# A change to a kernel

A Trainium2 kernel in raw Bass. Each change is traced through the code before it is run; then its result is given, and at the end why.

## The inputs

From the reference program:

~~~python
kernel_name = 'mk_cond_seq_d1_seqx_r2_4bd396'
~~~

The reference program's inputs, by name, type and shape:

~~~text
x: float32 [8, 1024, 512]
cond_1024: float32 [8, 512]
L0_cond_Wqkv: float32 [512, 1536]
L0_cond_Wproj: float32 [512, 512]
L0_cond_bproj: float32 [512]
L0_cond_W1: float32 [512, 2048]
L0_cond_b1: float32 [2048]
L0_cond_W2: float32 [2048, 512]
L0_cond_b2: float32 [512]
L0_cond_g1: float32 [512]
L0_cond_be1: float32 [512]
L0_cond_g2: float32 [512]
L0_cond_be2: float32 [512]
L0_cond_Wada: float32 [512, 3072]
L0_cond_bada: float32 [3072]
~~~

## The kernel

This version passes the check below. Parts that the changes do not touch are left out, as marked.

~~~python
from contextlib import ExitStack
import concourse.bass as bass
from concourse import mybir
ALU = mybir.AluOpType
ACT = mybir.ActivationFunctionType
AX_X = mybir.AxisListType.X
F32 = mybir.dt.float32
F32R = mybir.dt.float32r
P = 128
EPS = 1e-5
MASKED = -1e30
LOWEST = -3e38
GH = 4
HALF = 512
QUART = 256
NCH = 20
SLOTS = NCH // 2
BODY_STEPS = 2 * NCH
BODY_SLOTS = 2 * SLOTS
ERING = 8
SRING = 2
XB = 512
# ... lines 23 to 25 left out
A_NV, A_NQK = 4, 8
A_ITEMS = A_NV + A_NQK
# ... lines 28 to 31 left out
HIGH = (1, 0)
LOW = (0, 1)
QK_RING = 4
# ... lines 35 to 40 left out
MAX_AT = {1: (1, 3), 3: (1, 4), 5: (1, 5), 7: (1, 6), 9: (1, 7), 11: (1, 8)} | {15: (2, 0), 17: (2, 1), 19: (2, 2)}
MAX_FIRST_AT = dict(enumerate([(1, n) for n in range(6)])) | {7: (1, 6), 9: (1, 7), 11: (1, 8)}
JOIN_AT, MAX_TURN_AT = 12, 13
PLACE_AT = {15: (1, 1), 1: (0, 0)}
# ... lines 45 to 50 stand in the diff
OUT_LAG = 3
ATT_AT, ATT_SPLIT_AT, BASE_AT = 0, 1, 4
INVERT_AT = {5: 0, 9: 1, 14: 2, 15: 3}
PROJECT_AT = (5, 6)
# ... lines 55 to 61 left out
def score_chunks():
    out = []
    for quarter in reversed(range(4)):
        for kt in range(2 * quarter + 2):
            q0 = max(QUART * quarter, P * kt)
            out.append((quarter, kt, q0, QUART * (quarter + 1) - q0))
# ... lines 68 to 79 left out
NMX = len(MAXES)
MASKED_PIECES = [n for n, (_, diag) in enumerate(MAXES) if diag is not None]
def placed(chunks):
    return [(*chunk, sum(c[3] for c in chunks[:n])) for n, chunk in enumerate(chunks)]
# ... lines 84 to 92 stand in the diff
    for n, shares in enumerate(A_SHARES):
        if s < len(shares):
            return n, sum(shares[:s]), sum(shares[:s + 1])
        s -= len(shares)
# ... lines 97 to 100 left out
def max_at(u, h):
    if isinstance(u, int) and u == 0 and h == 0:
        return MAX_FIRST_AT | {r: piece for r, piece in MAX_AT.items() if piece[0] == 2}
    return MAX_AT
def wait(eng, sem, value):
    if isinstance(value, int) and value <= 0:
        return
    eng.wait_ge(sem, value)
def build(nc, x, cond, Wqkv, Wproj, bproj, W1, b1, W2, b2, g1, be1, g2, be2, Wada, bada, out):
    B, T, D = x.shape
    H, HD = 16, 32
# ... lines 112 to 114 left out
    ROWS = B * T
    QK3 = 3 * D
    SCALE = float(HD) ** -0.5
    IPB = H // GH
    NIT = B * IPB
    NU = NIT // 2
# ... lines 121 to 123 left out
    KTN = T // P
    assert NIT == NA == 32 and NXB == NU == 16 and KT == 4 and NR == 2 and T == 1024 and IPB == 4
    x_rows = x.rearrange("b t d -> (b t) d")
    out_rows = out.rearrange("b t d -> (b t) d")
    qk_dram = nc.dram_tensor("qk_split", (2, IPB, P, 2, ROWS), F32, kind="Internal").ap()
    v_dram = nc.dram_tensor("values", (ROWS, D), F32, kind="Internal").ap()
    o_dram = nc.dram_tensor("attended", (D, ROWS), F32, kind="Internal").ap()
    s_dram = nc.dram_tensor("sums", (H, ROWS), F32, kind="Internal").ap()
    mod_dram = nc.dram_tensor("modulation", (6, B, D), F32, kind="Internal").ap()
    with ExitStack() as keep:
        sems = {}
        def sem(name):
            if name not in sems:
                sems[name] = keep.enter_context(nc.semaphore(name))
            return sems[name]
# ... lines 139 to 157 left out
        qk_hl = sb(att, "qk_hl", [P, QK_RING, 2, XB])
# ... lines 159 to 165 left out
        with nc.sbuf_tensor("wada", [P, 6, KT, D], F32) as wada:
# ... lines 167 to 169 left out
        es = sb(att, "es", [P, SRING, GH, QUART])
# ... lines 171 to 179 left out
        ones = sb(att, "ones", [P, HD])
        o_sb = sb(att, "o_sb", [P, 2, HALF])
# ... lines 182 to 186 left out
        psA = psum(att, "psA", [P, 2, HALF])
        psO = psA[:, 0, :]
# ... lines 189 to 220 left out
        k_loaded = [sem(f"k_loaded{p}") for p in range(4)]
        m_loaded = [sem(f"m_loaded{s}") for s in range(2)]
        max_loaded = [sem(f"max_loaded{s}") for s in range(2)]
        v_loaded = [sem(f"v_loaded{s}") for s in range(2)]
# ... lines 225 to 230 stand in the diff
        wp_v = Wproj.rearrange("(k p) d -> p k d", p=P)
        wq_v = Wqkv.rearrange("(k p) n -> p k n", p=P)
        wa_v = Wada.rearrange("(k p) n -> p k n", p=P)
        W2_PIECES = FT // 2
        def w2_piece(t, n):
            return t[:, 2 * n:2 * n + 2, :]
        def past(eng, name):
            eng.sem_inc(sem(f"past_{name}"), 1)
        def group(u, ahead):
            i = u * 2 + ahead
            return i // IPB, i % IPB
        def score_bank(s, hp, with_a):
            n = (2 * s + hp) % (2 if with_a else 3)
            return (psT[:, n, :] if n < 2 else psA[:, 1, :]).rearrange("p (h q) -> p h q", h=2)
        def normalised(ia):
            return xn_first if isinstance(ia, int) and ia <= AHEAD else xin[:]
        def modulated(ia, k):
            return normalised(ia).rearrange("p r (k c) -> p k r c", k=KT)[:, k]
        def ended(u, s, with_a, after_a):
            if s >= 0:
                return (u + AHEAD, item_ended(s)) if with_a and item_ended(s) is not None else None
            return (u - 1 + AHEAD, item_ended(s + BODY_STEPS)) if after_a and item_ended(s + BODY_STEPS) is not None \
                else None
# ... lines 254 to 257 left out
        def key_cols(kt, par):
            c = P * kt + (T if kt < 2 and par else 0)
# ... lines 260 to 262 left out
        def _(sp):
# ... lines 264 to 269 left out
            def load_x(ia, r):
                if r == 0:
                    if isinstance(ia, int) and ia <= AHEAD + 1:
                        wait(sp, sem("xn_ready"), ia)
                    else:
                        sp.wait_ge(sem("xm_lo"), ia * KT)
                    past(sp, "sp")
                sp.dma_start(xin[:, r], x_rows[bass.ds(ia * XB + r * P, P)]).then_inc(sem(f"x_loaded{r}"), 16)
# ... lines 278 to 284 left out
            def store_modulation(first, end):
                sp.wait_ge(sem("mod_ready"), end)
                past(sp, "sp")
                sp.dma_start(mod_dram[first:end].rearrange("n b d -> b n d"), mod[:, first:end])\
                  .then_inc(sem("mod_stored"), 16)
            def a_store(ia, n):
                m = n - A_NV
                sp.wait_ge(sem("a_lo_done"), ia * A_NLO + m + 1)
                past(sp, "sp")
                sp.dma_start(qk_dram[m // IPB, m % IPB, :, :, bass.ds(ia * XB, XB)],
                             qk_hl[:, m % QK_RING]).then_inc(qk_stored[m % QK_RING], 16)
# ... lines 296 to 307 stand in the diff
                    qk_dram[kind, bass.ds(hg, 1)].rearrange("a (j c) s r -> (a j) c s r", j=GH)
                src = src[:, :, :, bass.ds(b * T + QUART * p, QUART)]
                sp.dma_start(tile[0:2 * HD, :, cols].bitcast(F32), src.rearrange("j c s r -> (c s) j r"))\
                  .then_inc(done[p], 16)
                sp.dma_start(tile[2 * HD:3 * HD, :, cols].bitcast(F32),
                             src[:, :, HIGH[kind]].rearrange("j c r -> c j r")).then_inc(done[p], 16)
            def load_k(u, ahead, p):
                wait(sp, sem("scores_ready"),
                     u * (2 * BODY_STEPS) + (ahead - 1) * (2 * NCH) + (4 * (LAST_SLOT[p] + 1) if p else 0))
                past(sp, "sp")
                c = QUART * p if p or ahead % 2 == 0 else T
                load_rows(u, ahead, p, K, kst, slice(c, c + QUART), k_loaded)
            def load_q(u, ahead, p):
                wait(sp, sem("scores_ready"), u * (2 * BODY_STEPS) + (ahead - 1) * (2 * NCH) + 4 * (LAST_SLOT[p] + 1))
                past(sp, "sp")
                c = QUART * (p % 2)
                load_rows(u, ahead, p, Q, qst[:, p // 2], slice(c, c + QUART), q_loaded)
            def load_max(u, ahead):
                b, hg = group(u, ahead)
                for s in (hg,) if isinstance(u, int) else range(QK_RING):
                    sp.wait_ge(qk_stored[s], (b + 1) * (2 * A_NQK // QK_RING * 16))
                    past(sp, "sp")
                wait(sp, sem("max_formed"), u * (2 * NMX) + (ahead - 1) * NMX)
                past(sp, "sp")
                for tile, kind in ((kmx, K), (qmx, Q)):
                    src = qk_dram[kind, hg, :, HIGH[kind]] if isinstance(u, int) else \
                        qk_dram[kind, bass.ds(hg, 1), :, HIGH[kind]].rearrange("a p r -> (a p) r")
                    sp.dma_start(tile[:, ahead % 2, :].bitcast(F32), src[:, bass.ds(b * T, T)])\
                      .then_inc(max_loaded[ahead % 2], 16)
            def load_v(u, ahead):
                b, hg = group(u, ahead)
                for s in range(V_RING):
                    sp.wait_ge(v_stored[s], (b + 1) * (2 * A_NV // V_RING * 16))
                    past(sp, "sp")
                wait(sp, sem("pv_done"), u * BODY_SLOTS + (ahead - 1) * SLOTS)
                past(sp, "sp")
                src = v_dram[bass.ds(b * T, T)].rearrange("(k p) c -> p k c", p=P)
                sp.dma_start(vst[:, ahead % 2], src[:, :, bass.ds(hg * P, P)]).then_inc(v_loaded[ahead % 2], 16)
# ... lines 346 to 367 left out
            for n in range(A_NV, A_ITEMS):
                a_store(AHEAD - 1, n)
            def load_piece(u, q):
                n = (u - PIECE_BODY) * 4 + q
                sp.wait_ge(sem("a_formed"), NXB * A_ITEMS)
                if isinstance(u, int) and u == NU - 1:
                    src = wp_v[:, 2 * q:2 * q + 2]
                    dst = wa[:, n].rearrange("p (k d) -> p k d", k=2)
                else:
                    src = w1_v[:, bass.ds((u - PIECE_BODY) * 2 + q // 2, 1), q % 2].rearrange("p k f -> p (k f)")
                    dst = wa[:, bass.ds(n, 1)].rearrange("p a f -> p (a f)")
                sp.dma_start(dst, src).then_inc(sem(f"w1p_loaded{q}"), 16)
            def body(u, with_a, with_ln, after_a, pieces):
                last = isinstance(u, int) and u == NU - 1
                for s in range(BODY_STEPS):
                    h, r = divmod(s, NCH)
                    ends = last and h == 1
# ... lines 385 to 391 left out
                    if r == LOAD_MAX_AT and not last:
                        load_max(u, h + 2)
                    if r == LOAD_V_AT and not ends:
                        load_v(u, h + 1)
                    if r in O_STORE_AT:
                        back, n = O_STORE_AT[r]
                        if not (isinstance(u, int) and u == 0 and h < back):
                            o_store(u, h - back, n)
                    item = ended(u, s - A_STORE_LAG, with_a, after_a)
                    if item and item[1] >= A_NV:
                        a_store(*item)
                    if with_ln and s in LOAD_X_AT:
                        load_x(u + AHEAD + 1, LOAD_X_AT.index(s))
                    if s in (1, 2, 3, 4) and s - 1 < pieces:
                        load_piece(u, s - 1)
            body(0, True, True, False, 0)
            with sp.Fori(1, NU - AHEAD - 1) as u:
                body(u, True, True, True, 0)
            body(NU - AHEAD - 1, True, False, True, 0)
            body(NU - AHEAD, False, False, True, 4)
            body(NU - 2, False, False, False, 4)
# ... lines 413 to 420 stand in the diff
                sp.dma_start(oin[:, 0], o_dram.rearrange("(k p) r -> p k r", p=P)[:, :, rows])\
                  .then_inc(sem("o_loaded"), 16)
                s_v = s_dram.rearrange("(k j) r -> j k r", j=GH)
                for j in range(GH):
                    sp.dma_start(oin[HD * j:HD * (j + 1), 1], s_v[j, :, rows].partition_broadcast(HD))\
                      .then_inc(sem("o_loaded"), 16)
            def load_gate(dst, m, u, done):
                b = u // IPB
                src = mod_dram[m, b] if isinstance(u, int) else \
                    mod_dram[m, bass.ds(b, 1)].rearrange("a d -> (a d)")
                sp.dma_start(dst, src.partition_broadcast(P)).then_inc(done, 16)
            def load_x_gate(u):
                wait(sp, sem("x1_based"), u)
# ... lines 434 to 436 left out
                wait(sp, sem("turned2"), 2 * u)
                sp.dma_start(xc[:], x_rows[bass.ds(u * RA, RA)].rearrange("(r p) d -> p r d", p=P))\
                  .then_inc(sem("xc_loaded"), 16)
            def load_gate2(u, par):
                wait(sp, sem("y_added"), 2 * (u - 1) if not isinstance(u, int) or u > 0 else 0)
                load_gate(gate2[:, par], 5, u, sem("gate2_loaded"))
            def store_rows(u, par):
                sp.wait_ge(sem("y_added"), 2 * u + 2)
                sp.dma_start(out_rows[bass.ds(u * RA, RA)].rearrange("(r p) d -> p r d", p=P), x1[:, par])\
# ... lines 446 to 470 left out
        def _(pe):
            pe.wait_ge(sem("ident_ready"), 1)
            pe.wait_ge(sem("silu_ready"), 1)
            for k in range(KT):
                mm = pe.transpose(psA[:, 0, k * B:(k + 1) * B], csb[:, 3, k * P:(k + 1) * P], ident[0:B, 0:B])
            mm.then_inc(sem("cond_turned"), 1)
            pe.wait_ge(sem("cond_copied"), 1)
            def modulation(first, end):
                for n in range(first, end + 1):
                    if n < end:
                        pe.wait_ge(sem(f"wada_loaded{n}"), 16)
                        wait(pe, sem("mod_ready"), n - 1)
                        for k in range(KT):
                            mm = pe.matmul(psT[0:B, n % 2, :], sT[:, k, :], wada[:, n, k, :],
                                           start=(k == 0), stop=(k == KT - 1))
                        mm.then_inc(sem("mod_formed"), 1)
                    if n > first:
                        pe.wait_ge(sem("mod_ready"), n)
                        for k in range(KT):
                            c = ((n - 1) * KT + k) * B
                            mm = pe.transpose(psS[:, int(n > 2), c:c + B], mod[:, n - 1, k * P:(k + 1) * P], ident[0:B, 0:B])
                        mm.then_inc(sem("mod_turned"), 1)
            modulation(0, 2)
            def a_turn(ia, k, alone):
# ... lines 495 to 497 left out
                if not alone:
                    pe.wait_ge(sem("a_copied"), (ia - 1) * A_ITEMS + TURN_AFTER[k])
                elif ia > 0 and k == 0:
                    pe.wait_ge(sem("a_copied"), (ia - 1) * A_ITEMS + TURN_AFTER_ALONE[0])
# ... lines 502 to 505 left out
                for r in range(NXR):
                    mm = pe.transpose(psA[:, bank, r * P:(r + 1) * P], normalised(ia)[:, r, k * P:(k + 1) * P], ident[:])
                mm.then_inc(sem("a_turned"), 1)
            def a_item(ia, n, first, end, alone, turns):
                bank = item_bank(n, alone)
                if first == 0:
# ... lines 512 to 515 left out
                    elif alone and n == 1:
                        pe.wait_ge(sem("a_copied"), ia * A_ITEMS)
                    elif alone and n <= TURN_AFTER_ALONE[0]:
                        pe.wait_ge(sem("a_copied"), ia * A_ITEMS + n - 1)
                    elif turns and n in TURN_AFTER:
                        pe.wait_ge(sem("a_modulated"), (ia + 1) * A_TURNS + TURN_AFTER.index(n) + 1)
                    else:
                        pe.wait_ge(sem("a_copied"), ia * A_ITEMS + n)
                for q in range(first, end):
# ... lines 525 to 528 left out
                    if n < A_NV:
                        a, w = ((xm_h, wqkv_h), (xm_h, wqkv_l), (xm_l, wqkv_h))[q % 3]
                        mm = pe.matmul(psA[:, bank, :], a[:, k, n * P:(n + 1) * P], w[:, k, 2 * D:3 * D], **ends)
                    else:
                        m = n - A_NV
                        a, w = ((xm_h, wqkv_h), (xm_l, wqkv_h), (xm_h, wqkv_l))[q % 3]
                        mm = pe.matmul(psA[:, bank, :], w[:, k, m * P:(m + 1) * P], a[:, k, :], **ends)
                    if n == A_ITEMS - 1 and q % 3 == 2 and k < KT - 1:
                        mm.then_inc(sem("xm_freed"), 1)
                if end == A_MM and first < A_MM:
                    mm.then_inc(sem("a_formed"), 1)
            def max_item(u, ahead, n):
                i = u * 2 + ahead
                if n == 0:
                    pe.wait_ge(max_loaded[ahead % 2], (u + ahead // 2 + 1) * 32)
                    wait(pe, sem("m_turned"), i)
                wait(pe, sem("max_reduced"), i * NMX + n)
                for qt, part, k0, w, col in placed(MAXES[n][0]):
                    for h in range(GH):
                        rows = slice(HD * h, HD * (h + 1))
                        mm = pe.matmul(psS[:, h, col:col + w], qmx[rows, ahead % 2, qt * P:(qt + 1) * P],
                                       kmx[rows, ahead % 2, k0:k0 + w], start=True, stop=True,
                                       skip_group_check=True)
                mm.then_inc(sem("max_formed"), 1)
            def max_turn(u, ahead):
                pe.wait_ge(sem("max_joined"), u * 2 + ahead + 1)
                pe.transpose(psS[0:GH * KTN, 0, 0:P], mxc[:].rearrange("p s h t -> p (s h t)"), ident[:])\
                  .then_inc(sem("max_turned"), 1)
            def scores(u, s, hp, with_a):
                h, c = divmod(s, NCH)
                quarter, kt, q0, w = CHUNKS[c]
# ... lines 560 to 565 left out
                first = 2 * s + hp
                wait(pe, sem("exp_done"), u * (2 * BODY_STEPS) + (first - 1 if with_a or first < 3 else first - 2))
                bank = score_bank(s, hp, with_a)
                for d in range(2):
                    hd = 2 * hp + d
# ... lines 571 to 584 stand in the diff
                    u, t = u - 1, t + BODY_SLOTS
                h, i = divmod(t, SLOTS)
                it = u * 2 + h
                if i == 0:
                    pe.wait_ge(v_loaded[h], (u + 1) * 16)
                if CHUNKS[2 * i][1] == 0:
                    wait(pe, sem("o_copied"), it * 4 + 3 - CHUNKS[2 * i][0])
                if i in DIAG_SLOTS:
                    pe.wait_ge(sem("masked"), it * len(DIAG) + 2 * DIAG_SLOTS.index(i) + 2)
                else:
                    pe.wait_ge(sem("exp_done"), (u * BODY_STEPS + 2 * t + 2) * 2)
                past(pe, "pe")
                for d in range(2):
                    quarter, kt, q0, w = CHUNKS[2 * i + d]
                    c = q0 - QUART * quarter
                    for hd in range(GH):
# ... lines 601 to 616 stand in the diff
                    h, r = divmod(s, NCH)
                    ahead = u == 0 and s == 0
                    if ahead:
                        a_item(AHEAD, *item_at(0), False, with_ln)
                    for hp in range(2):
                        scores(u, s, hp, with_a)
                    if with_ln and s in TURN_AT[:-1]:
                        a_turn(u + AHEAD + 1, TURN_AT.index(s), False)
                    at = item_at(s) if with_a else None
# ... lines 626 to 628 left out
                    if r == MAX_TURN_AT and not (last and h == 1):
                        max_turn(u, h + 1)
                    if r in max_at(u, h):
                        d, n = max_at(u, h)[r]
# ... lines 633 to 642 stand in the diff
                        a_turn(u + AHEAD + 1, A_TURNS - 1, False)
            for k in range(A_TURNS):
                a_turn(0, k, True)
            for ia in range(AHEAD):
# ... lines 647 to 651 left out
                for n in range(A_ITEMS):
# ... lines 653 to 658 left out
                    if n in TURN_AFTER_ALONE:
                        a_turn(ia + 1, TURN_AFTER_ALONE.index(n), True)
# ... lines 661 to 663 left out
            body(0, True, True)
            for u in range(1, NU - AHEAD - 1):
                body(u, True, True)
            body(NU - AHEAD - 1, True, False)
# ... lines 668 to 673 stand in the diff
                n = 0
                for k in range(KT):
                    for a, w in ((a_h, wp_h), (a_h, wp_l), (a_l, wp_h)):
                        mm = pe.matmul(psP[:, r, :], a[:, par, k, r * P:(r + 1) * P], w[:, k, :],
                                       start=(n == 0), stop=(n == 3 * KT - 1))
                        n += 1
                mm.then_inc(sem("projected"), 1)
            def turn2(u):
                pe.wait_ge(sem("xn2_ready"), u + 1)
                for n in range(2):
                    for k in range(2):
                        for r in range(NR):
                            mm = pe.transpose(psP[:, n, k * RA + r * P:k * RA + (r + 1) * P],
                                              xc[:, r, (2 * n + k) * P:(2 * n + k + 1) * P], ident[:])
                    mm.then_inc(sem("turned2"), 1)
            def hidden(u, par, m):
                if m == 0:
                    pe.wait_ge(sem("rows_lo"), u + 1)
                wait(pe, sem("gelu_done"), u * FT + m - 3)
                n = 0
                for k in range(KT):
                    for w, a in ((w1_h, a_h), (w1_h, a_l), (w1_l, a_h)):
                        mm = pe.matmul(psH[:, m % 4, 0:RA], w[:, k, m * P:(m + 1) * P], a[:, par, k, :],
                                       start=(n == 0), stop=(n == 3 * KT - 1))
                        n += 1
                mm.then_inc(sem("hidden_ready"), 1)
            def mlp_out(u, m):
                if isinstance(u, int) and u == 0 and m % 2 == 0:
                    pe.wait_ge(sem("w2_lo"), m // 2 + 1)
                pe.wait_ge(sem("h_lo"), u * FT + m + 1)
                for r in range(NR):
                    if m == 0:
                        wait(pe, sem("gated2"), 2 * u - 1 + r if not isinstance(u, int) or u > 0 else 0)
                    for n, (a, w) in enumerate(((h_h, w2_h), (h_h, w2_l), (h_l, w2_h))):
                        mm = pe.matmul(psY[:, r, :], a[:, m % 4, r * P:(r + 1) * P], w[:, m, :],
                                       start=(m == 0 and n == 0), stop=(m == FT - 1 and n == 2),
                                       skip_group_check=True)
                mm.then_inc(sem("mlp_done"), 1)
            def rows(u, par, prepare):
                for m in range(FT):
# ... lines 714 to 721 left out
                    elif not (isinstance(u, int) and u == 0):
# ... lines 723 to 737 left out
        def _(act):
# ... lines 739 to 741 left out
            act.activation(sT[:].rearrange("p k b -> p (k b)"), psA[:, 0, 0:KT * B], ACT.Copy)\
               .then_inc(sem("cond_copied"), 1)
            def a_modulate(ia, k, alone):
                b = ia // 2
                act.wait_ge(sem("a_turned"), ia * A_TURNS + k + 1)
                ca, cb = (coef[:, w, b, k:k + 1] if isinstance(ia, int) else
                          coef[:, w, bass.ds(b, 1), k] for w in (0, 1))
                act.activation(modulated(ia, k), psA[:, turn_bank(ia, k, alone), :].rearrange("p (r c) -> p r c", c=P),
                               ACT.Identity, scale=ca, bias=cb).then_inc(sem("a_modulated"), 1)
            def a_copy(ia, n, alone):
                if n < A_NV:
                    wait(act, v_stored[n % V_RING], (ia * (A_NV // V_RING) + n // V_RING) * 16)
                    dst, src = vout[:, n % V_RING], psA[:, item_bank(n, alone), :]
                else:
                    m = n - A_NV
                    wait(act, qk_stored[m % QK_RING], (ia * (A_NQK // QK_RING) + m // QK_RING) * 16)
# ... lines 758 to 777 stand in the diff
                act.activation(wa_h[:, bass.ds(n, 1)], wa[:, bass.ds(n, 1)], ACT.Copy)\
                   .then_inc(sem("w1p_hi"), 1)
            def v_store(ia, n):
                act.wait_ge(sem("a_copied"), ia * A_ITEMS + n + 1)
                past(act, "act")
                act.dma_start(v_dram[bass.ds(ia * XB + n * P, P)], vout[:, n]).then_inc(v_stored[n], 16)
            def place_max(u, ahead, half):
                wait(act, sem("scores_ready"),
                     u * (2 * BODY_STEPS) + (ahead - 1) * (2 * NCH) + 4 * (LAST_SLOT[2 * half] + 1))
                act.wait_ge(sem("m_turned"), u * 2 + ahead + 1)
                past(act, "act")
                act.dma_start(qst[96:97, half].rearrange("a j q -> a (j q)").bitcast(F32),
                              m_row[16 * half:16 * half + 16, :].bitcast(F32)).then_inc(m_loaded[half], 16)
            def body(u, with_a, with_ln, after_a, pieces):
                last = isinstance(u, int) and u == NU - 1
                for s in range(BODY_STEPS):
                    h, r = divmod(s, NCH)
                    exps(u, s, with_a)
                    if r in O_COPY_AT:
                        back, n = O_COPY_AT[r]
                        if not (isinstance(u, int) and u == 0 and h < back):
# ... lines 799 to 804 stand in the diff
                        a_copy(u + AHEAD, item_ended(s), False)
                    if with_ln and s in TURN_AT:
                        a_modulate(u + AHEAD + 1, TURN_AT.index(s), False)
                    if s in PIECE_AT and PIECE_AT[s] < pieces:
                        piece_high(u, PIECE_AT[s])
            for k in range(KT):
                act.wait_ge(sem(f"wqkv_loaded{k}"), 16)
                act.activation(wqkv_h[:, k, :], wqkv[:, k, :], ACT.Copy).then_inc(sem("wqkv_hi"), 1)
# ... lines 813 to 815 left out
            for ia in range(AHEAD):
                for n in range(A_ITEMS):
                    a_copy(ia, n, True)
                    if 0 < n <= A_NV:
                        v_store(ia, n - 1)
                    if n in TURN_AFTER_ALONE:
                        a_modulate(ia + 1, TURN_AFTER_ALONE.index(n), True)
            place_max(0, 0, 1)
            body(0, True, True, False, 0)
            with act.Fori(1, NU - AHEAD - 1) as u:
                body(u, True, True, True, 0)
            body(NU - AHEAD - 1, True, False, True, 0)
            body(NU - AHEAD, False, False, True, 4)
            body(NU - 2, False, False, False, 4)
# ... lines 830 to 837 stand in the diff
                act.dma_start(w2_piece(w2_full, n), w2_piece(w2_v, n)).then_inc(sem(f"w2_loaded{n}"), 16)
            def modulate2(u, par):
                b = u // IPB
                for n in range(2):
                    act.wait_ge(sem("turned2"), 2 * u + n + 1)
                    for k in range(2):
                        kk = 2 * n + k
                        ca, cb = (coef[:, w, b, kk:kk + 1] if isinstance(u, int) else
                                  coef[:, w, bass.ds(b, 1), kk] for w in (2, 3))
# ... lines 847 to 849 left out
            def gelu(u, m):
                wait(act, sem("mlp_done"), u * FT + m - 3)
# ... lines 852 to 869 left out
        def _(dve):
# ... lines 871 to 888 left out
            def coefficients(c, shift, scale):
                dve.wait_ge(sem("mod_turned"), 2 + 4 * c)
                turned = psS[:, c, 0:6 * KT * B].rearrange("p (n k b) -> p n k b", n=6, k=KT)
                for k in range(KT):
                    for w in range(2):
                        dve.tensor_scalar(coef[:, 2 * c + w, :, k], turned[:, scale, k, :], 1.0,
                                          gb[:, 2 * c + w, k:k + 1], ALU.add, ALU.mult).then_inc(sem("coef_step"), 1)
# ... lines 896 to 923 left out
            def a_split(ia, k):
                dve.wait_ge(sem("a_modulated"), ia * A_TURNS + k + 1)
                if not (isinstance(ia, int) and ia == 0):
                    past(dve, "dve")
                    if k < KT - 1:
                        dve.wait_ge(sem("xm_freed"), (ia - 1) * (KT - 1) + k + 1)
                    else:
                        dve.wait_ge(sem("a_formed"), ia * A_ITEMS)
# ... lines 932 to 935 left out
            def a_high(ia, n):
                if n >= A_NV:
                    m = n - A_NV
                    dve.wait_ge(sem("a_copied"), ia * A_ITEMS + n + 1)
                    dve.tensor_copy(qk_hl[:, m % QK_RING, HIGH[m // IPB]].bitcast(F32R),
                                    qk_hl[:, m % QK_RING, LOW[m // IPB]])\
                       .then_inc(sem("qk_hi"), 1)
            def max_item(u, ahead, n):
                i = u * 2 + ahead
                chunks, diag = MAXES[n]
                if n == 0:
                    wait(dve, sem("max_joined"), i)
                dve.wait_ge(sem("max_formed"), i * NMX + n + 1)
                if diag is not None:
                    at = psS[:].rearrange("p h (j c) -> p h j c", c=P)[:, :, diag]
                    dve.tensor_tensor(at, at, mask_q[:].to_broadcast([P, GH, len(chunks), P]), ALU.add)\
                       .then_inc(sem("max_masked"), 1)
                    dve.wait_ge(sem("max_masked"), i * len(MASKED_PIECES) + MASKED_PIECES.index(n) + 1)
# ... lines 954 to 959 stand in the diff
                first, second = (mx[:, part].rearrange("p h (s t) -> p s h t", s=2) for part in range(2))
                dve.tensor_tensor(mxc[:], first, second, ALU.max).then_inc(sem("max_joined"), 1)
            def max_row(u, ahead):
                i = u * 2 + ahead
                for s in range(2):
                    wait(dve, m_loaded[s], i * 16)
                dve.wait_ge(sem("max_turned"), i + 1)
                dve.tensor_copy(m_row[:], psS[0:GH * KTN, 0, 0:P]).then_inc(sem("m_turned"), 1)
            def body(u, with_a, with_ln, after_a):
# ... lines 969 to 974 stand in the diff
                        max_row(u, h + 1)
                    if with_a and s == SPLIT_LAST_AT and not (isinstance(u, int) and u == 0):
                        a_split(u + AHEAD, KT - 1)
                    if with_ln and s in SPLIT_AT:
                        a_split(u + AHEAD + 1, SPLIT_AT[s])
                    if r in max_at(u, h):
# ... lines 981 to 989 stand in the diff
                        ln_aggregate(u + AHEAD + 1)
                    if with_ln and s in LN_NORM_AT:
                        normalise(u + AHEAD + 1, LN_NORM_AT.index(s))
# ... lines 993 to 1001 left out
            for ia in range(AHEAD):
# ... lines 1003 to 1005 left out
                for n in range(A_ITEMS):
# ... lines 1007 to 1011 left out
                    if n == A_ITEMS - 1:
                        for k in range(KT - 1):
                            a_split(ia + 1, k)
                    a_high(ia, n)
# ... lines 1016 to 1028 left out
            body(0, True, True, False)
            with dve.Fori(1, NU - AHEAD - 1) as u:
                body(u, True, True, True)
            body(NU - AHEAD - 1, True, False, True)
# ... lines 1033 to 1038 stand in the diff
            def attended(u, par):
                dve.wait_ge(sem("sums_inverted"), KT * (u + 1))
                wait(dve, sem("hidden_ready"), (u - 1) * FT if not isinstance(u, int) or u > 1 else 0)
                dve.tensor_tensor(a_full[:, par], oin[:, 0], oin[:, 1], ALU.mult)\
# ... lines 1043 to 1049 left out
            def base(u):
# ... lines 1051 to 1054 left out
                dve.tensor_tensor(xc[:], xc[:], bias1[:].to_broadcast([P, NR, D]), ALU.add)\
                   .then_inc(sem("xc_based"), 1)
            def residual(u, par, r):
                dve.wait_ge(sem("projected"), u * NR + r + 1)
                wait(dve, sem("y_added"), 2 * (u - 1) + r - 1)
                dve.tensor_tensor(tmp[:, r], psP[:, r], gate1[:], ALU.mult).then_inc(sem("gated"), 1)
                dve.wait_ge(sem("gated"), u * NR + r + 1)
                if r == 0:
                    dve.wait_ge(sem("xc_based"), u + 1)
                    wait(dve, sem(f"out_stored{par}"), (u // 2) * 16 if isinstance(u, int) else u * 8 - 8 * par)
                dve.tensor_tensor(x1[:, par, r], xc[:, r], tmp[:, r], ALU.add).then_inc(sem("x1_step"), 1)
# ... lines 1066 to 1069 left out
            def deviation(u):
                for r in range(NR):
                    dve.wait_ge(sem("ln2_stats"), u * NR + r + 1)
                    past(dve, "dve")
# ... lines 1074 to 1099 left out
            def finish(u, par):
                dve.wait_ge(sem("mlp_done"), (u + 1) * FT)
                for r in range(NR):
                    wait(dve, sem("x1_step"), u * NR + r + 1)
                    dve.tensor_tensor(tmp[:, r], psY[:, r], gate2[:, par], ALU.mult).then_inc(sem("gated2"), 1)
                for r in range(NR):
# ... lines 1106 to 1108 left out
                    dve.tensor_tensor(x1[:, par, r], x1[:, par, r], tmp[:, r], ALU.add).then_inc(sem("y_added"), 1)
# ... lines 1110 to 1155 left out
        def _(pool):
# ... lines 1157 to 1162 left out
            pool.memset(ones[:], 1.0).then_inc(sem("ones_set"), 1)
# ... lines 1164 to 1170 left out
            def a_low(ia, n):
                if n >= A_NV:
                    m = n - A_NV
                    pool.wait_ge(sem("qk_hi"), ia * A_NQK + m + 1)
                    at = qk_hl[:, m % QK_RING, LOW[m // IPB]]
                    pool.tensor_tensor(at.bitcast(F32R), at, qk_hl[:, m % QK_RING, HIGH[m // IPB]],
                                       ALU.subtract).then_inc(sem("a_lo_done"), 1)
            def mask(u, s):
                if s % NCH in DIAG:
                    pool.wait_ge(sem("exp_done"), (u * BODY_STEPS + s) * 2 + 2)
                    past(pool, "pool")
                    at = e[:, s % ERING, :, 0:P]
                    pool.affine_select(out=at, in_=at, compare_op=ALU.is_ge, fill=0.0, base=0,
# ... lines 1184 to 1202 stand in the diff
                pool.wait_ge(sem("w1p_hi"), n + 1)
                low(wa_l[:, bass.ds(n, 1), cols], wa[:, bass.ds(n, 1), cols], wa_h[:, bass.ds(n, 1), cols])\
                    .then_inc(sem("w1p_lo"), 1)
            def body(u, with_a, with_ln, after_a, pieces):
                for s in range(BODY_STEPS):
                    mask(u, s)
                    if s % 2 == 1:
                        add(u, s // 2)
                    item = ended(u, s - 1, with_a, after_a)
                    if item:
                        a_low(*item)
# ... lines 1214 to 1223 left out
            for ia in range(AHEAD):
                for n in range(A_ITEMS):
# ... lines 1226 to 1229 left out
            past(pool, "pool")
            body(0, True, True, False, 0)
            with pool.Fori(1, NU - AHEAD - 1) as u:
                body(u, True, True, True, 0)
            body(NU - AHEAD - 1, True, False, True, 0)
            body(NU - AHEAD, False, False, True, 4)
            body(NU - 2, False, False, False, 4)
            body(NU - 1, False, False, False, 2)
# ... lines 1238 to 1288 left out
~~~

## The check

Each version is built for the chip and then run in the instruction-level simulator with its race detector on. The run must end, and the outputs must be finite and agree with the reference within bounds. A version can fail by a data race, a semaphore race, a deadlock, NaN or inf, wrong values, a read of memory that it has not written, or a refusal by the build. The simulator fills memory that was never written with NaN and refuses most reads of bytes that still belong to an earlier tile.

## Change 1, to the kernel above

~~~diff
--- before.py
+++ after.py
@@ -45,6 +45,7 @@
 LOAD_MAX_AT, LOAD_V_AT = 9, 12
 O_COPY_AT = {10: (0, 0), 16: (0, 1), 0: (1, 2), 2: (1, 3)}
 O_STORE_AT = {11: (0, 0), 17: (0, 1), 1: (1, 2), 3: (1, 3)}
+JOIN_SUMS_AT = {10: (0, 0), 16: (0, 1), 0: (1, 2), 2: (1, 3)}
 LOAD_QK_AT = {8: 3, 14: 2, 18: 1}
 LOAD_K0_AT, LOAD_Q0_AT = 2, 0
 RA = 256
@@ -84,9 +85,11 @@
 CHUNKS = score_chunks()
 DIAG = [c for c, (_, kt, q0, _) in enumerate(CHUNKS) if q0 == P * kt]
 DIAG_SLOTS = [i for i in range(SLOTS) if 2 * i in DIAG]
-OTHER_SLOTS = [i for i in range(SLOTS) if i not in DIAG_SLOTS]
 LAST_SLOT = {CHUNKS[2 * i][0]: i for i in DIAG_SLOTS}
-assert len(CHUNKS) == NCH and SLOTS % SRING == 0
+ADDED_BEFORE = [sum(1 if i in DIAG_SLOTS or CHUNKS[2 * i][1] == 0 else 2 for i in range(n)) for n in range(SLOTS + 1)]
+ADDS = ADDED_BEFORE[SLOTS]
+NQ = len(DIAG_SLOTS)
+assert len(CHUNKS) == NCH and NQ == 4
 assert sorted((qt, part) for chunks, _ in MAXES for qt, part, _, _ in chunks) == \
     [(qt, part) for qt in range(8) for part in range(1 + qt // 4)]
 def item_at(s):
@@ -225,6 +228,7 @@
         qk_stored = [sem(f"qk_stored{s}") for s in range(QK_RING)]
         v_stored = [sem(f"v_stored{s}") for s in range(V_RING)]
         o_stored = [sem(f"o_stored{s}") for s in range(2)]
+        s_stored = [sem(f"s_stored{s}") for s in range(2)]
         A_NLO = A_NQK
         w1_v = W1.rearrange("(k p) (h f) -> p k h f", p=P, h=2)
         w2_v = W2.rearrange("(k p) d -> p k d", p=P)
@@ -296,12 +300,20 @@
             def o_store(u, it, n):
                 i = u * 2 + it
                 b, hg = i // IPB, i % IPB
-                sp.wait_ge(sem("o_copied"), i * 4 + n + 1)
+                sp.wait_ge(sem("o_copied"), i * NQ + n + 1)
                 past(sp, "sp")
                 cols = bass.ds(b * T + QUART * (3 - n), QUART)
                 sp.dma_start(o_dram[bass.ds(hg * P, P), cols], o_sb[:, n % 2, 0:QUART]).then_inc(o_stored[n % 2], 16)
-                sp.dma_start(s_dram[bass.ds(hg * GH, GH), cols], o_sb[0:P:HD, n % 2, QUART:2 * QUART])\
-                  .then_inc(o_stored[n % 2], 16)
+                if n > 0:
+                    s_store(u, it, n - 1)
+                elif not (isinstance(u, int) and u == 0 and it == 0):
+                    s_store(u, it - 1, NQ - 1)
+            def s_store(u, it, n):
+                i = u * 2 + it
+                b, hg = i // IPB, i % IPB
+                cols = bass.ds(b * T + QUART * (3 - n), QUART)
+                sp.dma_start(s_dram[bass.ds(hg * GH, GH), cols], o_sb[0:P:HD, (n + 1) % 2, QUART:2 * QUART])\
+                  .then_inc(s_stored[(n + 1) % 2], 16)
             def load_rows(u, ahead, p, kind, tile, cols, done):
                 b, hg = group(u, ahead)
                 src = qk_dram[kind, hg].rearrange("(j c) s r -> j c s r", j=GH) if isinstance(u, int) else \
@@ -413,8 +425,12 @@
             body(NU - 1, False, False, False, 2)
             o_store(NU - 1, 1, 2)
             o_store(NU - 1, 1, 3)
+            sp.wait_ge(sem("o_copied"), NIT * NQ + 1)
+            past(sp, "sp")
+            s_store(NU - 1, 1, NQ - 1)
             for n in range(2):
-                sp.wait_ge(o_stored[n], 64 * NIT)
+                sp.wait_ge(o_stored[n], 32 * NIT)
+                sp.wait_ge(s_stored[n], 32 * NIT)
             def load_attended(u):
                 rows = bass.ds(u * RA, RA)
                 wait(sp, sem("att_ready"), u)
@@ -571,14 +587,14 @@
                     mm = pe.matmul(bank[:, d, 0:w], kst[0:97, hd, key_cols(kt, h)], qst[0:97, q0 // HALF, hd, q0 % HALF:q0 % HALF + w],
                                    start=True, stop=True, skip_group_check=True)
                 mm.then_inc(sem("scores_ready"), 1)
-            def added_sums(u, t):
-                h, i = divmod(t, SLOTS)
-                pe.wait_ge(sem("added"), (u * 2 + h) * SLOTS + i + 1)
+            def sums(u, it, n, opened):
+                i = u * 2 + it
+                pe.wait_ge(sem("added"), i * ADDS + ADDED_BEFORE[DIAG_SLOTS[n] + 1])
+                pe.wait_ge(sem("joined"), i * NQ + n + 1)
                 past(pe, "pe")
                 for hd in range(GH):
-                    mm = pe.matmul(psO[HD * hd:HD * (hd + 1), QUART:2 * QUART], ones[:],
-                                   es[:, i % SRING, hd, :], start=False, stop=True,
-                                   skip_group_check=True)
+                    mm = pe.matmul(psO[HD * hd:HD * (hd + 1), QUART:2 * QUART], ones[:], es[:, n % SRING, hd, :],
+                                   start=not opened, stop=True, skip_group_check=True)
                 mm.then_inc(sem("summed"), 1)
             def values(u, t):
                 if t < 0:
@@ -601,16 +617,13 @@
                         mm = pe.matmul(psO[HD * hd:HD * (hd + 1), c:c + w], vst[:, h, kt, HD * hd:HD * (hd + 1)],
                                        e[:, (2 * t + d) % ERING, hd, 0:w], start=(kt == 0), stop=True,
                                        skip_group_check=True)
+                mm.then_inc(sem("pv_done"), 1)
                 if i in DIAG_SLOTS:
-                    for hd in range(GH):
-                        mm = pe.matmul(psO[HD * hd:HD * (hd + 1), QUART:QUART + P], ones[:],
-                                       e[:, 2 * t % ERING, hd, 0:P], start=False, stop=True, skip_group_check=True)
-                    pe.wait_ge(sem("added"), it * SLOTS + i + 1)
-                    past(pe, "pe")
-                    for hd in range(GH):
-                        mm = pe.matmul(psO[HD * hd:HD * (hd + 1), QUART + P:2 * QUART], ones[:],
-                                       es[:, i % SRING, hd, 0:P], start=False, stop=True, skip_group_check=True)
-                mm.then_inc(sem("pv_done"), 1)
+                    n = DIAG_SLOTS.index(i)
+                    if n > 0:
+                        sums(u, h, n - 1, True)
+                    elif not (isinstance(u, int) and u == 0 and h == 0):
+                        sums(u, h - 1, NQ - 1, True)
             def body(u, with_a, with_ln):
                 last = isinstance(u, int) and u == NU - 1
                 for s in range(BODY_STEPS):
@@ -633,10 +646,7 @@
                         if not (last and h + d >= 2):
                             max_item(u, h + d, n)
                     if s % 2 == 1 and not (isinstance(u, int) and u == 0 and s == 1):
-                        t = s // 2
-                        if t >= 2 and (t - 2) % SLOTS not in DIAG_SLOTS:
-                            added_sums(u, t - 2)
-                        values(u, t - 1)
+                        values(u, s // 2 - 1)
                     if late:
                         a_item(u + AHEAD, *at, False, with_ln)
                     if with_ln and s == TURN_AT[-1]:
@@ -668,6 +678,8 @@
             for u in range(NU - AHEAD, NU):
                 body(u, False, False)
             values(NU - 1, BODY_SLOTS - 1)
+            pe.wait_ge(sem("o_copied"), NIT * NQ)
+            sums(NU - 1, 1, NQ - 1, False)
             def project(u, par, r):
                 pe.wait_ge(sem("att_lo"), u + 1)
                 wait(pe, sem("y2_done"), 2 * (u - 1) + r + 1 if not isinstance(u, int) or u > 0 else 0)
@@ -758,20 +770,38 @@
                     dst, src = qk_hl[:, m % QK_RING, LOW[m // IPB]], psA[:, item_bank(n, alone), :]
                 act.wait_ge(sem("a_formed"), ia * A_ITEMS + n + 1)
                 act.activation(dst, src, ACT.Copy).then_inc(sem("a_copied"), 1)
+            def through(u, t):
+                back, i = divmod(t, SLOTS)
+                it = u * 2 + back
+                wait(act, sem("pv_done"), it * SLOTS + i + 1)
+                wait(act, sem("added"), it * ADDS + ADDED_BEFORE[i + 1])
+                if i in DIAG_SLOTS:
+                    n = DIAG_SLOTS.index(i)
+                    wait(act, sem("joined"), it * NQ + n + 1)
             def exps(u, s, with_a):
                 c = s % NCH
                 w = CHUNKS[c][3]
                 if s % 2 == 0:
-                    wait(act, sem("pv_done"), u * BODY_SLOTS + s // 2 - 2)
+                    through(u, s // 2 - ERING // 2)
                 for hp in range(2):
                     act.wait_ge(sem("scores_ready"), (u * BODY_STEPS + s) * 2 + hp + 1)
                     act.activation(e[:, s % ERING, 2 * hp:2 * hp + 2, 0:w], score_bank(s, hp, with_a)[:, :, 0:w],
                                    ACT.Exp, scale=SCALE).then_inc(sem("exp_done"), 1)
             def o_copy(u, it, n):
                 i = u * 2 + it
-                wait(act, o_stored[n % 2], i * 64 + n // 2 * 32)
-                act.wait_ge(sem("pv_done"), i * SLOTS + LAST_SLOT[3 - n] + 1)
-                act.activation(o_sb[:, n % 2, :], psO, ACT.Copy).then_inc(sem("o_copied"), 1)
+                wait(act, o_stored[n % 2], i * 32 + n // 2 * 16)
+                if isinstance(u, int) and i == 0 and n == 0:
+                    act.wait_ge(sem("pv_done"), LAST_SLOT[3] + 1)
+                    act.activation(o_sb[:, 0, 0:QUART], psO[:, 0:QUART], ACT.Copy).then_inc(sem("o_copied"), 1)
+                else:
+                    wait(act, s_stored[n % 2], i * 32 + n // 2 * 16 - (16 if n % 2 == 0 else 0))
+                    act.wait_ge(sem("summed"), i * NQ + n)
+                    act.activation(o_sb[:, n % 2, :], psO, ACT.Copy).then_inc(sem("o_copied"), 1)
+            def a_high(ia, n):
+                m = n - A_NV
+                act.wait_ge(sem("a_copied"), ia * A_ITEMS + n + 1)
+                act.activation(qk_hl[:, m % QK_RING, HIGH[m // IPB]].bitcast(F32R),
+                               qk_hl[:, m % QK_RING, LOW[m // IPB]], ACT.Copy).then_inc(sem("qk_hi"), 1)
             def piece_high(u, q):
                 n = (u - PIECE_BODY) * 4 + q
                 act.wait_ge(sem(f"w1p_loaded{q}"), (u - PIECE_BODY + 1) * 16)
@@ -799,6 +829,9 @@
                             o_copy(u, h - back, n)
                     if with_a and item_ended(s - 1) is not None and item_ended(s - 1) < A_NV:
                         v_store(u + AHEAD, item_ended(s - 1))
+                    item = ended(u, s - 1, with_a, after_a)
+                    if item and item[1] >= A_NV:
+                        a_high(*item)
                     if r in PLACE_AT and not (last and h + PLACE_AT[r][0] == 2):
                         place_max(u, h + PLACE_AT[r][0], PLACE_AT[r][1])
                     if with_a and item_ended(s) is not None:
@@ -830,8 +863,12 @@
             body(NU - 1, False, False, False, 2)
             o_copy(NU - 1, 1, 2)
             o_copy(NU - 1, 1, 3)
+            act.wait_ge(s_stored[0], 32 * NIT - 16)
+            act.wait_ge(sem("summed"), NIT * NQ)
+            act.activation(o_sb[:, 0, QUART:2 * QUART], psO[:, QUART:2 * QUART], ACT.Copy).then_inc(sem("o_copied"), 1)
             for n in range(2):
-                act.wait_ge(o_stored[n], 64 * NIT)
+                act.wait_ge(o_stored[n], 32 * NIT)
+                act.wait_ge(s_stored[n], 32 * NIT)
             for n in range(W2_PIECES):
                 if n == 0:
                     act.wait_ge(sem("o_loaded"), 5 * 16)
@@ -954,6 +991,17 @@
                 for qt, part, _, w, col in placed(chunks):
                     reduce = dve.tensor_reduce(mx[:, part, :, qt], psS[:, :, col:col + w], AX_X, ALU.max)
                 reduce.then_inc(sem("max_reduced"), 1)
+            def join_sums(u, it, n):
+                i = u * 2 + it
+                t = DIAG_SLOTS[n]
+                first = e[:, (it * NCH + 2 * t) % ERING]
+                if n < NQ - 1:
+                    dve.wait_ge(sem("added"), i * ADDS + ADDED_BEFORE[t + 1])
+                    dve.tensor_tensor(es[:, n % SRING], es[:, n % SRING], first, ALU.add).then_inc(sem("joined"), 1)
+                else:
+                    dve.wait_ge(sem("masked"), (i + 1) * len(DIAG))
+                    dve.wait_ge(sem("summed"), i * NQ + n - 1)
+                    dve.tensor_copy(es[:, n % SRING, :, 0:P], first[:, :, 0:P]).then_inc(sem("joined"), 1)
             def max_join(u, ahead):
                 i = u * 2 + ahead
                 dve.wait_ge(sem("max_reduced"), i * NMX + NMX)
@@ -969,6 +1017,10 @@
                 last = isinstance(u, int) and u == NU - 1
                 for s in range(BODY_STEPS):
                     h, r = divmod(s, NCH)
+                    if r in JOIN_SUMS_AT:
+                        back, n = JOIN_SUMS_AT[r]
+                        if not (isinstance(u, int) and u == 0 and h < back):
+                            join_sums(u, h - back, n)
                     if r == JOIN_AT and not (last and h == 1):
                         max_join(u, h + 1)
                     if r == MAX_TURN_AT and not (last and h == 1):
@@ -981,9 +1033,6 @@
                         d, n = max_at(u, h)[r]
                         if not (last and h + d >= 2):
                             max_item(u, h + d, n)
-                    item = ended(u, s - 1, with_a, after_a)
-                    if item:
-                        a_high(*item)
                     if with_ln and s in LN_STATS_AT:
                         ln_stats(u + AHEAD + 1, LN_STATS_AT.index(s))
                     if with_ln and s == LN_AGGR_AT:
@@ -1033,6 +1082,8 @@
             body(NU - AHEAD, False, False, True)
             body(NU - 2, False, False, False)
             body(NU - 1, False, False, False)
+            join_sums(NU - 1, 1, 2)
+            join_sums(NU - 1, 1, 3)
             def invert(u, k):
                 dve.wait_ge(sem("o_loaded"), 5 * 16 * (u + 1))
                 dve.reciprocal(oin[:, 1, k], oin[:, 1, k]).then_inc(sem("sums_inverted"), 1)
@@ -1184,19 +1235,31 @@
                                        pattern=[[0, GH], [1, P]], channel_multiplier=-1).then_inc(sem("masked"), 1)
             def add(u, t):
                 h, i = divmod(t, SLOTS)
-                first, second, to = e[:, 2 * t % ERING], e[:, (2 * t + 1) % ERING], es[:, i % SRING]
+                it = u * 2 + h
+                n = NQ - 1 - CHUNKS[2 * i][0]
+                first, second, to = e[:, 2 * t % ERING], e[:, (2 * t + 1) % ERING], es[:, n % SRING]
+                begins = CHUNKS[2 * i][1] == 0
+                before = it * ADDS + ADDED_BEFORE[i]
                 if i in DIAG_SLOTS:
-                    pool.wait_ge(sem("masked"), (u * 2 + h) * len(DIAG) + 2 * DIAG_SLOTS.index(i) + 2)
-                    first, second, to = first[:, :, P:QUART], second[:, :, 0:P], to[:, :, 0:P]
+                    pool.wait_ge(sem("masked"), it * len(DIAG) + 2 * n + 2)
                 else:
                     pool.wait_ge(sem("exp_done"), (u * BODY_STEPS + 2 * t + 2) * 2)
-                last = (i - SRING) % SLOTS
-                if last in DIAG_SLOTS:
-                    wait(pool, sem("pv_done"), u * BODY_SLOTS + t - SRING + 1)
+                if begins:
+                    wait(pool, sem("summed"), it * NQ + n - 1)
                 else:
-                    wait(pool, sem("summed"), (u * 2 + h) * len(OTHER_SLOTS) + OTHER_SLOTS.index(last) + 1)
+                    pool.wait_ge(sem("added"), before)
                 past(pool, "pool")
-                pool.tensor_tensor(to, first, second, ALU.add).then_inc(sem("added"), 1)
+                if i in DIAG_SLOTS:
+                    other = first if begins else to
+                    pool.tensor_tensor(to[:, :, P:QUART], other[:, :, P:QUART], second[:, :, 0:P], ALU.add)\
+                        .then_inc(sem("added"), 1)
+                elif begins:
+                    pool.tensor_tensor(to, first, second, ALU.add).then_inc(sem("added"), 1)
+                else:
+                    pool.tensor_tensor(to, to, first, ALU.add).then_inc(sem("added"), 1)
+                    pool.wait_ge(sem("added"), before + 1)
+                    past(pool, "pool")
+                    pool.tensor_tensor(to, to, second, ALU.add).then_inc(sem("added"), 1)
             def piece_low(u, q, part):
                 n = (u - PIECE_BODY) * 4 + q
                 cols = slice(part * 512, (part + 1) * 512)
~~~

### Trace

1. Inventory of the hunks.
- Constants: `JOIN_SUMS_AT`, `ADDED_BEFORE`, `ADDS`, `NQ`; `OTHER_SLOTS` is gone.
- SP: `s_stored[0..1]`; `o_store` splits off `s_store`, which reads `o_sb[.., (n+1)%2, 256:512]`; a tail store and new totals.
- PE: `sums` replaces `added_sums` and the diagonal sum matmuls; `pv_done` moves earlier; a final `sums` opens with start=True.
- ACT: `through`, new `o_copy` waits, `a_high` taken over in the bodies, a tail copy.
- DVE: `join_sums` added, body `a_high` removed. Pool: `add` accumulates a whole quarter into `es[n % 2]`.

2. Constants. The chunks are quarter 3 with kt 0..7, then 6, 4 and 2 chunks. Slots 0-3, 4-6, 7-8 and 9 hold the quarters, so `DIAG_SLOTS` = [3,6,8,9]. The adds per slot are 1,2,2,1,1,2,1,1,1,1, so `ADDED_BEFORE` = 0,1,3,5,6,7,9,10,11,12,13 and `ADDS` = 13. In `add`, n = 3 - quarter, and its branches issue exactly those counts.

3. Are the sums complete? Quarter 3: slot 0 writes first+second over 256 columns, slots 1 and 2 add both chunks, and slot 3 adds `second[:, :, 0:P]` to columns 128:256 (kt 7 starts at query 896). DVE then adds all of `first` (kt 6, 256 wide). Quarter 0, slot 9: Pool writes 128:256 as first plus second, and DVE copies `first[:, :, 0:P]` to 0:128. Every column is written before PE reads it, and each chunk is counted once.

4. Reuse of `es`. Slots 0,4,7,9 begin with `summed >= it*4+n-1`, the count after the sum two quarters back in the same buffer. For n=0 it is the previous item's n=2 (4(it-1)+3 = 4it-1). Non-beginning slots wait `added >= before`, and the second add waits `before + 1`, so the Pool read-modify-writes are ordered by completions, which the Trainium skill's GPSIMD page asks for where cores could differ. DVE for n<3 waits the slot's own add. For n=3 it runs beside Pool on disjoint columns and waits `summed >= i*4+2`, covering the n=1 readers. PE waits both `added` and `joined`. No hole in `es`.

5. Reuse of `e`. Readers are values, add and join, beside Pool's in-place `mask`. At s=14, `through` gets t=3: `pv_done` 4, `added` 6, `joined` 1. At s=0 of a later body t=-4 gives it=2u-1, i=6: the old item's slot 6, including its join. In body 0 the values are nonpositive and skipped by `wait`. The DVE index for it=-1 is (-20+2t)%8, equal to (20+2t)%8. The old `pv_done` distance was tighter than needed; four slots are the eight-entry ring exactly.

6. PSUM bits in `psO`. Do late sums add onto stale values? The kt=0 matmul of quarter n has start=True, and per the Trainium skill's PSUM page it clears bits over the whole bank in the written quadrant. Each hd is one quadrant. `sums(n-1)` comes once after that, at the diagonal slot, start=False, so it overwrites columns 256:512. Slot 9 also does kt 0 (start), kt 1, then sums(2). The last sum has no opener and uses start=True, after `o_copied >= NIT*NQ`, so losing the bits of the copied half is harmless.

7. ACT reading `psO`. `o_copy(i,n)` waits `summed >= 4i+n`, the increment for quarter n-1, whose matmuls follow the values of quarter n. Matmuls complete in order on PE, so both halves are ready. The first copy (i=0,n=0) has no sum and takes only columns 0:256 on `pv_done >= 4`. The next `psO` write is a beginning slot and waits `o_copied` = 4it+3-quarter: 1 for slot 4. Bank access stays exclusive.

8. `o_sb` halves and DMA counts. Sum n is copied with slot (n+1)%2, as `s_store` reads it; n=3 goes to half 0 at the next item's n=0. Before (i,0), half 0 has had 2i-1 sum stores: 32i-16. Before (i,2): 32i. Half 1: 32i and 32i+16. All match. Output stores: 32i + 16*(n//2). Each semaphore has one DMA in flight, since its next copy waits the previous one. Tail: ACT waits 1008 of `s_stored[0]`, copies and makes `o_copied` 129; SP waits 129 and stores. Totals are 64 stores per semaphore, 1024 = 32*NIT. Does phase two load too early? SP waits all four semaphores first.

9. Deadlock, by step. PE: slot 3 at r=9 (with the old sum 3), slot 6 at 15 (sum 0), slot 8 at 19 (sum 1), slot 9 at next r=1 (sum 2). DVE joins at 10, 16, next 0, next 2. Sum 0 at 15 needs join 10; sum 1 at 19 needs join 16; sum 2 at 1 needs join 0; sum 3 at 9 needs join 2. Join n=3 needs sum 1, done at 19. ACT copies at 10,16,0,2 follow PE 9,15,19,1. Pool begins at 1 (needs sum 2, PE 1), 9 (sum 3, PE 9), 15 (sum 0), 19 (sum 1). Those PE steps need masks from Pool 19, 7, 13 and 17, all earlier. `exps` at 14, 20, next 4 and next 6 need joins 10, 16, 0, 2. PE issues `max_item` before values in a step, so DVE is not stuck on a maximum at 15 or 1. No cycle appears.

10. Last item. DVE issues joins 2 and 3 after the body; join 3 needs summed 126, from PE s=39. PE's closing `values` needs join 2 and `o_copied` 127, given by ACT's copy n=2 after its body. Copy n=3 needs summed 127, then PE proceeds to sum 128. It ends.

11. `a_high` on ACT. It waits ACT's own `a_copied`, reads LOW, writes HIGH rounded to F32R as the `wa_h` copies round, and increments `qk_hi`. Ring slots are protected by the `qk_stored` wait in `a_copy`, since the store reads both halves. The item of s=39 is handled at s=0 of the next body through `after_a`. Pool's `a_low` at step s waits ACT step s, which needs only earlier Pool steps.

12. Can the two writers of `qk_hi` meet each other's waits? The bodies imply `AHEAD` = 3: DVE gives counts 1..24 in the prologue. ACT's first is item 3, n=4, after `place_max(0, 0, 1)`, which waits `m_turned >= 1`. That DVE `max_row` should sit after the prologue loop in DVE's strict queue; the calling lines 1016 to 1028 are left out. The last split of block 3 would lead the same way through PE. On what is printed the 24th increment precedes ACT's.

13. Legality. Pool touches only SBUF, and `join_sums` uses SBUF operands from partition 0. Three semaphores are added to an unprinted total. The surviving DVE `a_high(ia, n)` in the prologue still has its definition.

14. Weighing. No fault was reached. The riskiest new access is DVE's read of the diagonal `e` chunk against ACT's overwrite, closed by `wait(act, sem("joined"), it * NQ + n + 1)`. The remaining doubt is the shared `qk_hi` handoff from DVE to ACT. The forecast is a pass.

Verdict before the run: it passes the check (chance of passing: 83 in 100).

### Result

The version passed the check. It also gave the right result on a Trainium2 chip.

## Why change 1 passed

A near version failed with a data race:

~~~text
PsumBankConflict: PSUM bank conflict (core 0): PE WRITE(psA) and the earlier Activation READ(psA) both use PSUM bank 6, partitions 0-31, and nothing orders them: the earlier instruction is Activation instruction #112 and engine PE is only synchronized with Activation instructions through #111.
Prior Instruction I-17830 : ACT Activation wait:S[summed]>=1 out=[dt.float32@o_sb_set+256:[[1024, 128], [1, 256]]] in=[dt.float32@psA_set+256:[[1024, 128], [1, 256]], 0, 1, 0] func=ActivationFunctionType.Copy  update:S[s_copied]++1
[cut]
~~~

From that version to this one (the hunks that bear on the fault; 7 others are left out):

~~~diff
--- before.py
+++ after.py
@@ -46,8 +46,5 @@
 O_COPY_AT = {10: (0, 0), 16: (0, 1), 0: (1, 2), 2: (1, 3)}
 O_STORE_AT = {11: (0, 0), 17: (0, 1), 1: (1, 2), 3: (1, 3)}
-JOIN_SUMS_AT = {10: (0, 0), 16: (0, 1), 0: (1, 2)}
-SUMS_AT = {13: (0, 0), 19: (0, 1), 1: (1, 2), 5: (1, 3)}
-S_COPY_AT = {14: (0, 0), 0: (1, 1), 2: (1, 2), 6: (1, 3)}
-S_STORE_AT = {15: (0, 0), 1: (1, 1), 3: (1, 2), 7: (1, 3)}
+JOIN_SUMS_AT = {10: (0, 0), 16: (0, 1), 0: (1, 2), 2: (1, 3)}
 LOAD_QK_AT = {8: 3, 14: 2, 18: 1}
 LOAD_K0_AT, LOAD_Q0_AT = 2, 0
@@ -595,20 +590,10 @@
             def sums(u, it, n, opened):
                 i = u * 2 + it
-                wait(pe, sem("s_copied"), i * NQ + n)
-                if n < NQ - 1:
-                    pe.wait_ge(sem("joined"), i * (NQ - 1) + n + 1)
-                else:
-                    pe.wait_ge(sem("added"), (i + 1) * ADDS)
+                pe.wait_ge(sem("added"), i * ADDS + ADDED_BEFORE[DIAG_SLOTS[n] + 1])
+                pe.wait_ge(sem("joined"), i * NQ + n + 1)
                 past(pe, "pe")
                 for hd in range(GH):
-                    to = psO[HD * hd:HD * (hd + 1), QUART:2 * QUART]
-                    if n < NQ - 1:
-                        mm = pe.matmul(to, ones[:], es[:, n % SRING, hd, :], start=not opened, stop=True,
-                                       skip_group_check=True)
-                    else:
-                        pe.matmul(to[:, 0:P], ones[:], e[:, (it * NCH + NCH - 2) % ERING, hd, 0:P],
-                                  start=not opened, stop=True, skip_group_check=True)
-                        mm = pe.matmul(to[:, P:QUART], ones[:], es[:, n % SRING, hd, P:QUART],
-                                       start=not opened, stop=True, skip_group_check=True)
+                    mm = pe.matmul(psO[HD * hd:HD * (hd + 1), QUART:2 * QUART], ones[:], es[:, n % SRING, hd, :],
+                                   start=not opened, stop=True, skip_group_check=True)
                 mm.then_inc(sem("summed"), 1)
             def values(u, t):
@@ -634,4 +619,10 @@
                                        skip_group_check=True)
                 mm.then_inc(sem("pv_done"), 1)
+                if i in DIAG_SLOTS:
+                    n = DIAG_SLOTS.index(i)
+                    if n > 0:
+                        sums(u, h, n - 1, True)
+                    elif not (isinstance(u, int) and u == 0 and h == 0):
+                        sums(u, h - 1, NQ - 1, True)
             def body(u, with_a, with_ln):
                 last = isinstance(u, int) and u == NU - 1
@@ -657,8 +648,4 @@
                     if s % 2 == 1 and not (isinstance(u, int) and u == 0 and s == 1):
                         values(u, s // 2 - 1)
-                    if r in SUMS_AT:
-                        back, n = SUMS_AT[r]
-                        if not (isinstance(u, int) and u == 0 and h < back):
-                            sums(u, h - back, n, True)
                     if late:
                         a_item(u + AHEAD, *at, False, with_ln)
@@ -692,6 +679,6 @@
                 body(u, False, False)
             values(NU - 1, BODY_SLOTS - 1)
-            sums(NU - 1, 1, 2, True)
-            sums(NU - 1, 1, 3, False)
+            pe.wait_ge(sem("o_copied"), NIT * NQ)
+            sums(NU - 1, 1, NQ - 1, False)
             def project(u, par, r):
                 pe.wait_ge(sem("att_lo"), u + 1)
@@ -807,12 +791,11 @@
                 i = u * 2 + it
                 wait(act, o_stored[n % 2], i * 32 + n // 2 * 16)
-                act.wait_ge(sem("pv_done"), i * SLOTS + LAST_SLOT[3 - n] + 1)
-                act.activation(o_sb[:, n % 2, 0:QUART], psO[:, 0:QUART], ACT.Copy).then_inc(sem("o_copied"), 1)
-            def s_copy(u, it, n):
-                i = u * 2 + it
-                wait(act, s_stored[n % 2], i * 32 + n // 2 * 16)
-                act.wait_ge(sem("summed"), i * NQ + n + 1)
-                act.activation(o_sb[:, n % 2, QUART:2 * QUART], psO[:, QUART:2 * QUART], ACT.Copy)\
-                   .then_inc(sem("s_copied"), 1)
+                if isinstance(u, int) and i == 0 and n == 0:
+                    act.wait_ge(sem("pv_done"), LAST_SLOT[3] + 1)
+                    act.activation(o_sb[:, 0, 0:QUART], psO[:, 0:QUART], ACT.Copy).then_inc(sem("o_copied"), 1)
+                else:
+                    wait(act, s_stored[n % 2], i * 32 + n // 2 * 16 - (16 if n % 2 == 0 else 0))
+                    act.wait_ge(sem("summed"), i * NQ + n)
+                    act.activation(o_sb[:, n % 2, :], psO, ACT.Copy).then_inc(sem("o_copied"), 1)
             def a_high(ia, n):
                 m = n - A_NV
@@ -845,8 +828,4 @@
                         if not (isinstance(u, int) and u == 0 and h < back):
                             o_copy(u, h - back, n)
-                    if r in S_COPY_AT:
-                        back, n = S_COPY_AT[r]
-                        if not (isinstance(u, int) and u == 0 and h < back):
-                            s_copy(u, h - back, n)
                     if with_a and item_ended(s - 1) is not None and item_ended(s - 1) < A_NV:
                         v_store(u + AHEAD, item_ended(s - 1))
~~~

The weakest place is PSUM `psO`, where ACT copies a sum while PE has more matmuls for the same bank.

In the near version `SUMS_AT` issued sum 0 after `values` of slot 5, inside an open quarter, and `s_copy` read columns 256:512 with `summed` as its only wait on PE. On PE only the next `sums` waited for `s_copied`. PE's next values, slot 6, start no quarter and so do not wait for `o_copied` either. They write columns 0:256 of the same bank in the same quadrants. The message names that ACT read, `wait:S[summed]>=1`, and a PE write to `psA`. The slot 6 matmul is the likely partner.

Here a sum is issued at the next quarter's diagonal slot, behind that quarter's last values. One `o_copy` reads both halves after `act.wait_ge(sem("summed"), i * NQ + n)`. The next writer of the bank opens a quarter and meets `wait(pe, sem("o_copied"), it * 4 + 3 - CHUNKS[2 * i][0])`, and the closing sum waits for `NIT * NQ`.

The deciding rule, in the Trainium skill's PSUM page and in the message, is that two engines are kept apart per bank and 32-partition quadrant. Disjoint columns do not help.

The trace in hindsight. The forecast was right. Step 7 decided it: `summed >= 4i+n` puts the copy behind both halves, and the next quarter's first matmul waits for `o_copied`, 1 for slot 4. Step 6 covers the closing sum with 128. Step 14 ranked the `e` overwrite as riskiest; the near version's run points to the `psO` handoff, which the trace had already closed.

The recount gives 13 adds, waits of 1008, 126, 127 and 129, and totals of 1024.

Step 12 rested on left-out lines for the call of `max_row`; the pass shows no race on `qk_hi` in the simulator. It also settles the semaphore total of step 13.

To carry over. When a change adds a second result to a PSUM bank, list every PE write to that bank after the result and check that the first one waits for the engine copying it out, even where the columns differ.
